# Combine phase: the weighted sum of x1 and the two expert outputs moves from VectorE to TensorE, through diagonal weight matrices and PSUM

A Trainium2 kernel in raw Bass, reviewed for correctness before it was run.

## The reference

~~~python
import numpy as np
import jax
import jax.numpy as jnp
def _softmax(x, axis=-1):
    return jax.nn.softmax(x, axis=axis)
def _gelu(x):
    return jax.nn.gelu(x, approximate=True)
def _silu(x):
    return jax.nn.silu(x)
def _sigmoid(x):
    return jax.nn.sigmoid(x)
def _layernorm(x, axis=-1, eps=1e-05):
    m = jnp.mean(x, axis=axis, keepdims=True)
    v = jnp.var(x, axis=axis, keepdims=True)
    return (x - m) / jnp.sqrt(v + eps)
def _scatter_add(tgt, idx, src, axis=0):
    return tgt.at[idx].add(src)
def _segment_sum(src, seg, n):
    return jax.ops.segment_sum(src, seg, n)
kernel_name = 'mk_seq_postln_d1_jaxref_r4_78abd4'
def setup_inputs(seed: int=0):
    np.random.seed(seed)
    _w = jnp.asarray
    def _L0_attn_setup():
        import jax, jax.numpy as jnp
        import numpy as np
        N_HEAD = 16
        LATENT = 32
        def _rotate_half(x):
            xe = x[..., ::2]
            xo = x[..., 1::2]
            return jnp.stack((-xo, xe), axis=-1).reshape(x.shape)
        def _rope_tables(T, latent_dim, dtype):
            inv_freq = 1.0 / 10000.0 ** (jnp.arange(0, latent_dim, 2, dtype=jnp.float32) / latent_dim)
            t = jnp.arange(T, dtype=jnp.float32)
            freqs = jnp.outer(t, inv_freq)
            cos = jnp.repeat(jnp.cos(freqs), 2, axis=-1)[:, :latent_dim]
            sin = jnp.repeat(jnp.sin(freqs), 2, axis=-1)[:, :latent_dim]
            return (cos.astype(dtype), sin.astype(dtype))
        key = jax.random.key(seed)
        ks = jax.random.split(key, 14)
        C = 256
        hd = C // N_HEAD
        L = LATENT
        s = 0.02
        return {'x': jax.random.normal(ks[0], (4, 512, C), jnp.float32), 'c_attn_w': jax.random.normal(ks[1], (3 * C, C), jnp.float32) * s, 'c_attn_b': jnp.zeros((3 * C,), jnp.float32), 'q2l_w': jax.random.normal(ks[2], (L, hd), jnp.float32) * s, 'q2l_b': jnp.zeros((L,), jnp.float32), 'kv2l_w': jax.random.normal(ks[3], (L, hd), jnp.float32) * s, 'kv2l_b': jnp.zeros((L,), jnp.float32), 'l2o_w': jax.random.normal(ks[4], (hd, L), jnp.float32) * s, 'l2o_b': jnp.zeros((hd,), jnp.float32), 'wqk_w': jax.random.normal(ks[5], (L, L), jnp.float32) * s, 'wqk_b': jnp.zeros((L,), jnp.float32), 'cproj_w': jax.random.normal(ks[6], (C, C), jnp.float32) * s, 'cproj_b': jnp.zeros((C,), jnp.float32)}
    _L0_attn_in = _L0_attn_setup()
    def _L0_ffn_setup():
        import jax, jax.numpy as jnp
        import numpy as np
        DIM = 256
        E = 8
        K = 2
        EPS = 1e-05
        def _ln(x, g, b):
            mu = jnp.mean(x, axis=-1, keepdims=True)
            var = jnp.mean(jnp.square(x - mu), axis=-1, keepdims=True)
            return (x - mu) * jax.lax.rsqrt(var + EPS) * g + b
        key = jax.random.key(seed)
        ks = jax.random.split(key, 8)
        H = 2 * DIM
        s_in = 1.0 / np.sqrt(DIM)
        s_h = 1.0 / np.sqrt(H)
        return {'x': jax.random.normal(ks[0], (2, 512, DIM), dtype=jnp.float32), 'gate_w': jax.random.uniform(ks[1], (DIM, E), minval=-s_in, maxval=s_in, dtype=jnp.float32), 'w1': jax.random.uniform(ks[2], (E, DIM, H), minval=-s_in, maxval=s_in, dtype=jnp.float32), 'b1': jax.random.uniform(ks[3], (E, H), minval=-s_in, maxval=s_in, dtype=jnp.float32), 'ln1_g': jnp.ones((E, H), dtype=jnp.float32), 'ln1_b': jnp.zeros((E, H), dtype=jnp.float32), 'w2': jax.random.uniform(ks[4], (E, H, DIM), minval=-s_h, maxval=s_h, dtype=jnp.float32), 'b2': jax.random.uniform(ks[5], (E, DIM), minval=-s_h, maxval=s_h, dtype=jnp.float32), 'ln_g': jnp.ones((DIM,), dtype=jnp.float32), 'ln_b': jnp.zeros((DIM,), dtype=jnp.float32)}
    _L0_ffn_in = _L0_ffn_setup()
    _d = {'L0_attn_x': _L0_attn_in['x'], 'L0_attn_c_attn_w': _L0_attn_in['c_attn_w'], 'L0_attn_c_attn_b': _L0_attn_in['c_attn_b'], 'L0_attn_q2l_w': _L0_attn_in['q2l_w'], 'L0_attn_q2l_b': _L0_attn_in['q2l_b'], 'L0_attn_kv2l_w': _L0_attn_in['kv2l_w'], 'L0_attn_kv2l_b': _L0_attn_in['kv2l_b'], 'L0_attn_l2o_w': _L0_attn_in['l2o_w'], 'L0_attn_l2o_b': _L0_attn_in['l2o_b'], 'L0_attn_wqk_w': _L0_attn_in['wqk_w'], 'L0_attn_wqk_b': _L0_attn_in['wqk_b'], 'L0_attn_cproj_w': _L0_attn_in['cproj_w'], 'L0_attn_cproj_b': _L0_attn_in['cproj_b'], 'L0_ffn_gate_w': _L0_ffn_in['gate_w'], 'L0_ffn_w1': _L0_ffn_in['w1'], 'L0_ffn_b1': _L0_ffn_in['b1'], 'L0_ffn_ln1_g': _L0_ffn_in['ln1_g'], 'L0_ffn_ln1_b': _L0_ffn_in['ln1_b'], 'L0_ffn_w2': _L0_ffn_in['w2'], 'L0_ffn_b2': _L0_ffn_in['b2'], 'L0_ffn_ln_g': _L0_ffn_in['ln_g'], 'L0_ffn_ln_b': _L0_ffn_in['ln_b']}
    _x0 = _d['L0_attn_x']
    _d['L0_attn_x'] = jax.random.normal(jax.random.fold_in(jax.random.key(seed), 1), (8, 1024, 256), dtype=_x0.dtype)
    del _x0
    return _d
def reference(L0_attn_x, L0_attn_c_attn_w, L0_attn_c_attn_b, L0_attn_q2l_w, L0_attn_q2l_b, L0_attn_kv2l_w, L0_attn_kv2l_b, L0_attn_l2o_w, L0_attn_l2o_b, L0_attn_wqk_w, L0_attn_wqk_b, L0_attn_cproj_w, L0_attn_cproj_b, L0_ffn_gate_w, L0_ffn_w1, L0_ffn_b1, L0_ffn_ln1_g, L0_ffn_ln1_b, L0_ffn_w2, L0_ffn_b2, L0_ffn_ln_g, L0_ffn_ln_b):
    def _L0_attn_ref(x, c_attn_w, c_attn_b, q2l_w, q2l_b, kv2l_w, kv2l_b, l2o_w, l2o_b, wqk_w, wqk_b, cproj_w, cproj_b):
        import jax, jax.numpy as jnp
        import numpy as np
        N_HEAD = 16
        LATENT = 32
        def _rotate_half(x):
            xe = x[..., ::2]
            xo = x[..., 1::2]
            return jnp.stack((-xo, xe), axis=-1).reshape(x.shape)
        def _rope_tables(T, latent_dim, dtype):
            inv_freq = 1.0 / 10000.0 ** (jnp.arange(0, latent_dim, 2, dtype=jnp.float32) / latent_dim)
            t = jnp.arange(T, dtype=jnp.float32)
            freqs = jnp.outer(t, inv_freq)
            cos = jnp.repeat(jnp.cos(freqs), 2, axis=-1)[:, :latent_dim]
            sin = jnp.repeat(jnp.sin(freqs), 2, axis=-1)[:, :latent_dim]
            return (cos.astype(dtype), sin.astype(dtype))
        B, T, C = x.shape
        H = N_HEAD
        hd = C // H
        L = q2l_w.shape[0]
        qkv = x @ c_attn_w.T + c_attn_b
        q, k, v = jnp.split(qkv, 3, axis=2)
        def heads(t):
            return t.reshape(B, T, H, hd).transpose(0, 2, 1, 3)
        q, k, v = (heads(q), heads(k), heads(v))
        q_lat = q @ q2l_w.T + q2l_b
        k_lat = k @ kv2l_w.T + kv2l_b
        v_lat = v @ kv2l_w.T + kv2l_b
        cos, sin = _rope_tables(T, L, x.dtype)
        cos = cos[None, None]
        sin = sin[None, None]
        q_lat = q_lat * cos + _rotate_half(q_lat) * sin
        k_lat = k_lat * cos + _rotate_half(k_lat) * sin
        q_for_k = q_lat @ wqk_w.T + wqk_b
        att = jnp.einsum('bhql,bhkl->bhqk', q_for_k, k_lat) * L ** (-0.5)
        causal = jnp.tril(jnp.ones((T, T), dtype=bool))
        att = jnp.where(causal[None, None], att, -jnp.inf)
        att = jax.nn.softmax(att, axis=-1)
        y_lat = jnp.einsum('bhqk,bhkl->bhql', att, v_lat)
        y = y_lat @ l2o_w.T + l2o_b
        y = y.transpose(0, 2, 1, 3).reshape(B, T, C)
        return y @ cproj_w.T + cproj_b
    def _L0_ffn_ref(x, gate_w, w1, b1, ln1_g, ln1_b, w2, b2, ln_g, ln_b):
        import jax, jax.numpy as jnp
        import numpy as np
        DIM = 256
        E = 8
        K = 2
        EPS = 1e-05
        def _ln(x, g, b):
            mu = jnp.mean(x, axis=-1, keepdims=True)
            var = jnp.mean(jnp.square(x - mu), axis=-1, keepdims=True)
            return (x - mu) * jax.lax.rsqrt(var + EPS) * g + b
        shape = x.shape
        xf = x.reshape(-1, shape[-1])
        gates = jax.nn.softmax(xf @ gate_w, axis=-1)
        topw, topi = jax.lax.top_k(gates, K)
        topw = topw / jnp.sum(topw, axis=-1, keepdims=True)
        combine = jnp.sum(topw[:, :, None] * jax.nn.one_hot(topi, E, dtype=xf.dtype), axis=1)
        h = jnp.einsum('td,edh->teh', xf, w1) + b1
        h = _ln(h, ln1_g, ln1_b)
        h = jax.nn.gelu(h, approximate=False)
        y = jnp.einsum('teh,ehd->ted', h, w2) + b2
        out = jnp.einsum('ted,te->td', y, combine)
        out = _ln(out + xf, ln_g, ln_b)
        return out.reshape(shape)
    x = L0_attn_x
    x = _layernorm(x + _L0_attn_ref(x, L0_attn_c_attn_w, L0_attn_c_attn_b, L0_attn_q2l_w, L0_attn_q2l_b, L0_attn_kv2l_w, L0_attn_kv2l_b, L0_attn_l2o_w, L0_attn_l2o_b, L0_attn_wqk_w, L0_attn_wqk_b, L0_attn_cproj_w, L0_attn_cproj_b), axis=-1)
    x = _layernorm(x + _L0_ffn_ref(x, L0_ffn_gate_w, L0_ffn_w1, L0_ffn_b1, L0_ffn_ln1_g, L0_ffn_ln1_b, L0_ffn_w2, L0_ffn_b2, L0_ffn_ln_g, L0_ffn_ln_b), axis=-1)
    return x
_drawn_inputs = setup_inputs
def setup_inputs(seed=0):
    import zlib
    import numpy as np
    out = dict(_drawn_inputs(seed))
    spreads = {'L0_attn_c_attn_b': (0.0, 0.8),
     'L0_attn_q2l_b': (0.0, 0.8),
     'L0_attn_kv2l_b': (0.0, 0.8),
     'L0_attn_l2o_b': (0.0, 0.1),
     'L0_attn_wqk_b': (0.0, 0.8),
     'L0_attn_cproj_b': (0.0, 0.1),
     'L0_ffn_ln1_g': (1.0, 0.2),
     'L0_ffn_ln1_b': (0.0, 0.569),
     'L0_ffn_ln_g': (1.0, 0.2),
     'L0_ffn_ln_b': (0.0, 0.1)}
    factors = {'L0_attn_c_attn_w': 8.0,
     'L0_attn_q2l_w': 8.0,
     'L0_attn_kv2l_w': 8.0,
     'L0_attn_l2o_w': 7.786,
     'L0_attn_wqk_w': 8.0,
     'L0_ffn_b1': 6.037,
     'L0_ffn_b2': 5.949}
    for name, (base, spread) in spreads.items():
        noise = np.random.default_rng([zlib.crc32(name.encode()), seed]).standard_normal(out[name].shape)
        drawn = base * np.exp(spread * noise) if base else spread * noise
        out[name] = jnp.asarray(drawn.astype(out[name].dtype))
    for name, factor in factors.items():
        out[name] = (out[name] * factor).astype(out[name].dtype)
    return out
~~~

## The kernel before

This version passed the check below.

Parts that the change does not touch are left out, as marked.

~~~python
from contextlib import ExitStack
import numpy as np
import concourse.bass as bass
from concourse import mybir
F32, F32R, BF16 = mybir.dt.float32, mybir.dt.float32r, mybir.dt.bfloat16
I32, U32 = mybir.dt.int32, mybir.dt.uint32
ACT = mybir.ActivationFunctionType
ALU = mybir.AluOpType
AX_X = mybir.AxisListType.X
P = 128
B, T, C = 8, 1024, 256
NH, HD, L = 16, 16, 32
HG = P // L
GROUPS = NH // HG
KC = C // P
TB = T // P
HALF = 512
E, H = 8, 512
FC = H // P
TILES = B * TB
MAX_TILES = 2 * TILES + E
HALF_TILES = MAX_TILES // 2
CG = 4
BF16_BITS = ("mask", "before", "ones")
EPS = 1e-5
NEG = -1e30
STEPS = [(0, (0, 1)), (0, (2, 3)), (1, (0, 1)), (1, (2, 3)), (1, (4, 5)), (1, (6, 7))]
DIAG_STEPS = (0, 1, 4, 5)
UNITS = GROUPS * B
VW = HD + 1
def weight_phase(nc, dram, wts, consts, lat_dram):
    with ExitStack() as ctx:
        sb = lambda name, shape, dt=F32: ctx.enter_context(nc.sbuf_tensor(name, shape, dt))
        sem = lambda name: ctx.enter_context(nc.semaphore(name))
# ... lines 35 to 50 left out
        lat_ps = [ctx.enter_context(nc.psum_tensor(f"lat_ps{i}", [P, HALF], F32)) for i in range(4)]
        vo_ps = [ctx.enter_context(nc.psum_tensor(f"vo_ps{i}", [P, HALF], F32)) for i in range(2)]
        m_ps = ctx.enter_context(nc.psum_tensor("m_ps", [P, HALF], F32))
        b_ps = ctx.enter_context(nc.psum_tensor("b_ps", [P, HALF], F32))
# ... lines 55 to 106 left out
        def _(dve):
# ... lines 108 to 112 left out
            nc.vector.tensor_scalar(vo_b[:].rearrange("p i c -> p (i c)"), b_ps[:, 2 * P:4 * P], lo_b[:, 0:1], None,
                                    ALU.add).then_inc(vo_b_ready, 1)
            for kc in range(KC):
                for side in range(2):
# ... lines 117 to 128 left out
            dve.wait_ge(zb_done, 1)
            nc.vector.tensor_tensor(wts["z_bias"][:], m_ps[:, 0:C], cproj_b[:], ALU.add).then_inc(split, 1)
            dve.wait_ge(split, 1)
PLACES = {
# ... lines 133 to 138 left out
def attention_phase(nc, dram, wts, consts, lat_dram, inv_dram, x1_dram, logits_dram):
    with ExitStack() as ctx:
        sb = lambda name, shape, dt=F32: ctx.enter_context(nc.sbuf_tensor(name, shape, dt))
        sem = lambda name: ctx.enter_context(nc.semaphore(name))
# ... lines 143 to 170 left out
        ring = [ctx.enter_context(nc.psum_tensor(f"ring{i}", [P, HALF], F32)) for i in range(4)]
        sc = [ctx.enter_context(nc.psum_tensor(f"scores_T{i}", [P, HALF], F32)) for i in range(3)]
        o_ps = ctx.enter_context(nc.psum_tensor("o_ps", [P, HALF], F32))
# ... lines 174 to 244 left out
        RING = ("S", "U", "WQ", "MT", "C", "ZT", "G", "V")
# ... lines 246 to 263 left out
        def _(sp):
            for it in items:
# ... lines 266 to 280 left out
                elif kind == "STACK":
# ... lines 282 to 288 left out
                    for i, src in enumerate(((hi[0], hi[0], u[0]), (hi[1], u[1], hi[1]))[side]):
                        sp.dma_start(dst[L * i:L * i + L].bitcast(F32), src[:, cols]).then_inc(stacked[side][part], 16)
                elif kind == "MD":
                    for i, (src, signal) in enumerate(((max_hi, max_hi_ready), (max_lo, max_lo_ready))):
# ... lines 293 to 328 left out
        def _(pe):
            for it in items:
# ... lines 331 to 336 left out
                if kind == "B":
# ... lines 338 to 344 left out
                    for j, (kb, q0, w, cols) in enumerate(blocks):
                        if t + j >= 3:
                            pe.wait_ge(exp_done, t + j - 2)
                        nc.tensor.matmul(sc[(t + j) % 3][:, HALF - w:HALF], k_stack[:, n % 2, h, P * kb:P * kb + P],
                                         q_stack[c][:, row_buf(n, c), h, q0 - HALF * c:q0 - HALF * c + w],
                                         start=True, stop=True).then_inc(sc_full, 1)
                elif kind == "PV":
                    s, j = it[2:]
# ... lines 353 to 363 left out
                    for h in range(HG):
                        last = nc.tensor.matmul(o_ps[32 * h:32 * h + VW, q0 - HALF * c:HALF],
                                                v_ones[:, b % 2, kb, HG * g + h, :], probs[:, s % 2, h, cols],
                                                start=kb == 0, stop=kb == 4 * c + 3)
                    last.then_inc(pv_done, 1)
                elif kind == "V":
                    if it[2] == 0:
                        pe.wait_ge(x_lo_ready, KC * (n + 1))
                    for j in range(2):
# ... lines 373 to 375 left out
                        for i, (a, w_, kc) in enumerate(terms):
                            last = nc.tensor.matmul(out[:, C * j:C * j + C], a[:, kc, t], w_[:, kc, :],
                                                    start=i == 0, stop=i == 5)
                    last.then_inc(ring_full, 1)
                elif kind == "U":
                    side, part = it[2:]
# ... lines 382 to 386 left out
                    for i, (w_, a, kc) in enumerate(terms):
                        last = nc.tensor.matmul(out[:], lat_w[:, kc, side, w_, :], a[:, kc, cols],
                                                start=i == 0, stop=i == 5)
                    last.then_inc(ring_full, 1)
                elif kind == "WQ":
                    part = it[2]
                    pe.wait_ge(rope_done[0], 2 * n + part + 1)
                    nc.tensor.matmul(out[:], wts["wqk"][:], u[0][:, HALF * part:HALF * part + HALF],
                                     start=True, stop=True).then_inc(ring_full, 1)
                elif kind == "S":
                    h, qb, part = it[2:]
# ... lines 398 to 405 left out
                    nc.tensor.matmul(out[:, 0:k1 - k0], q_stack[qb // 4][0:3 * L, row_buf(n, qb // 4), h, P * (qb % 4):P * (qb % 4) + P],
                                     k_stack[0:3 * L, n % 2, h, k0:k1], start=True, stop=True).then_inc(ring_full, 1)
                elif kind == "MT":
                    pe.wait_ge(max_taken, 48 * n + 48)
                    nc.tensor.transpose(out[0:HG * TB, 0:P], neg_max[:, n % 2, :],
                                        consts["ident"][:]).then_inc(ring_full, 1)
                elif kind == "C":
                    tb = it[2]
                    if tb == 0:
                        pe.wait_ge(y_ready, 2 * n + 2)
                    for i in range(2):
                        last = nc.tensor.matmul(out[:, 0:C], y_T[:, i, P * tb:P * tb + P], wts["cproj"][:, i, :],
                                                start=i == 0, stop=i == 1)
                    last.then_inc(ring_full, 1)
                elif kind == "ZT":
                    tb = it[2]
                    pe.wait_ge(x1_ready, TB * n + tb + 1)
                    for kc in range(KC):
                        last = nc.tensor.transpose(out[:, P * kc:P * kc + P], z[:, tb, P * kc:P * kc + P],
                                                   consts["ident"][:])
                    last.then_inc(ring_full, 1)
                elif kind == "G":
                    tb = it[2]
                    pe.wait_ge(z_T_ready, TB * n + tb + 1)
                    for kc in range(KC):
                        last = nc.tensor.matmul(out[:, 0:E], z_T[:, tb % 2, P * kc:P * kc + P],
                                                wts["gate"][:, kc, :], start=kc == 0, stop=kc == KC - 1)
                    last.then_inc(ring_full, 1)
        @block.scalar
        def _(act):
            for it in items:
# ... lines 437 to 463 left out
                elif kind == "KH":
                    cols = slice(HALF * it[2], HALF * it[2] + HALF)
                    act.wait_ge(rope_done[1], 2 * n + it[2] + 1)
                    nc.scalar.activation(hi[1][:, cols].bitcast(F32R), u[1][:, cols],
                                         ACT.Identity).then_inc(k_hi_ready, 1)
                elif kind == "MT":
                    act.wait_ge(ring_full, place + 1)
                    if n:
                        act.wait_ge(max_row, 64 * n)
                    nc.scalar.activation(max_hi[:], src[0:HG * TB, 0:P], ACT.Identity).then_inc(max_hi_ready, 1)
                elif kind == "OE":
                    c = it[2]
# ... lines 476 to 479 left out
                    if n == 0 and c == 0:
                        act.wait_ge(consts_set, 3)
                    nc.scalar.activation(o_sb[:, HALF * c:HALF * c + HALF], o_ps[:], ACT.Identity).then_inc(o_moved, 1)
                elif kind == "V":
                    i = it[2]
# ... lines 485 to 487 left out
                    nc.scalar.activation(v_ones[:, n % 2, 2 * i:2 * i + 2, :, 0:HD],
                                         src[:].rearrange("p (t h d) -> p t h d", t=2, h=NH),
                                         ACT.Identity).then_inc(v_ready, 1)
                elif kind == "ZT":
                    tb = it[2]
                    act.wait_ge(ring_full, place + 1)
                    if TB * n + tb >= 2:
                        act.wait_ge(logits_ready, TB * n + tb - 1)
                    nc.scalar.activation(z_T[:, tb % 2, :], src[:, 0:C], ACT.Identity).then_inc(z_T_ready, 1)
        @block.vector
        def _(dve):
            nc.vector.memset(v_ones[:], 1.0).then_inc(consts_set, 1)
            nc.vector.memset(o_ps[:], 0.0).then_inc(consts_set, 1)
            for it in items:
# ... lines 502 to 515 left out
                elif kind == "QL":
# ... lines 517 to 520 left out
                    nc.vector.scalar_tensor_tensor(out=u[0][:, cols].bitcast(F32R), in0=src[:],
                                                   scalar=wts["q_bias"][:, 0:1], in1=hi[0][:, cols],
                                                   op0=ALU.add, op1=ALU.subtract).then_inc(q_lo_ready, 1)
                elif kind == "KL":
                    part = it[2]
# ... lines 526 to 529 left out
                elif kind == "S":
# ... lines 531 to 534 left out
                    if qb >= 4 and part == 0:
                        nc.vector.tensor_reduce(neg_part[:, n % 2, col], src[:], AX_X, ALU.max,
                                                negate=True).then_inc(max_taken, 1)
                    else:
                        if part == 1:
# ... lines 540 to 553 left out
                elif kind == "C":
# ... lines 555 to 557 left out
                    if tb == 0:
                        dve.wait_ge(z_biased, n + 1)
                    nc.vector.tensor_tensor(z[:, tb, :], src[:, 0:C], z[:, tb, :], ALU.add).then_inc(z_ready, 1)
                    dve.wait_ge(z_ready, done)
                    nc.vector.bn_stats(z_stats[:, tb, :], z[:, tb, :]).then_inc(stats_ready, 1)
                    dve.wait_ge(stats_ready, done)
                    nc.vector.bn_aggr(z_mv[:, tb, :], z_stats[:, tb, :]).then_inc(mv_ready, 1)
                elif kind == "NX":
# ... lines 566 to 568 left out
                    nc.vector.tensor_scalar(z[:, tb, :], z[:, tb, :], z_mv[:, tb, 0:1], z_rstd[:, tb:tb + 1],
                                            ALU.subtract, ALU.mult).then_inc(x1_ready, 1)
                elif kind == "G":
                    tb = it[2]
                    dve.wait_ge(ring_full, place + 1)
                    if tb == 0 and n:
                        dve.wait_ge(logits_stored, 16 * n)
                    nc.vector.tensor_copy(logits[:, tb, :], src[:, 0:E]).then_inc(logits_ready, 1)
        @block.gpsimd
        def _(pool):
# ... lines 579 to 583 left out
            for it in items:
                kind, n = it[:2]
                if kind == "ROPE":
# ... lines 587 to 589 left out
                    if op == 0:
                        pool.wait_ge(rot_loaded[s], 32 * n + 32)
                        nc.gpsimd.tensor_tensor(u[s][:, cols], u[s][:, cols], consts["cos"][:, cols],
                                                ALU.mult).then_inc(cos_done[s], 1)
                    elif op == 1:
                        nc.gpsimd.tensor_tensor(u_rot[s][:, cols], u_rot[s][:, cols], consts["sin"][:, cols],
                                                ALU.mult).then_inc(sin_done[s], 1)
                    else:
                        pool.wait_ge(cos_done[s], done)
                        pool.wait_ge(sin_done[s], done)
                        nc.gpsimd.tensor_tensor(u[s][:, cols], u[s][:, cols], u_rot[s][:, cols],
                                                ALU.add).then_inc(rope_done[s], 1)
                elif kind == "B":
                    s, h = it[2:]
# ... lines 604 to 609 left out
                elif kind == "Y":
                    pool.wait_ge(inv_spread, 16 * n + 16)
                    pool.wait_ge(packed, 64 * n + 64)
                    pair = n % GROUPS // 2
                    nc.gpsimd.tensor_tensor(y_T[:, pair, :], y_T[:, pair, :], inv_rep[:], ALU.mult).then_inc(y_ready, 1)
                elif kind == "ZB":
                    pool.wait_ge(res_loaded, 16 * n + 16)
                    nc.gpsimd.tensor_tensor(z[:], z[:], wts["z_bias"][:].unsqueeze(1).to_broadcast([P, TB, C]),
                                            ALU.add).then_inc(z_biased, 1)
                elif kind == "NORM":
                    pool.wait_ge(mv_ready, TB * n + TB)
                    nc.gpsimd.tensor_scalar(z_ve[:], z_mv[:, :, 1], EPS, None, ALU.add).then_inc(ve_ready, 1)
                    pool.wait_ge(ve_ready, n + 1)
                    nc.gpsimd.tensor_tensor(z_rstd[:], z_ve[:], half[:], ALU.pow).then_inc(rstd_ready, 1)
def routing_phase(nc, dram, logits_dram, experts, routes, token_of_slot):
    with ExitStack() as ctx:
        sb = lambda name, shape, dt=F32: ctx.enter_context(nc.sbuf_tensor(name, shape, dt))
        sem = lambda name: ctx.enter_context(nc.semaphore(name))
# ... lines 628 to 652 left out
        within_ps = ctx.enter_context(nc.psum_tensor("within_ps", [P, HALF], F32))
        count_ps = ctx.enter_context(nc.psum_tensor("count_ps", [P, HALF], F32))
        tok_ps = ctx.enter_context(nc.psum_tensor("tok_ps", [P, HALF], F32))
# ... lines 656 to 694 left out
        def _(pe):
# ... lines 696 to 698 left out
            nc.tensor.matmul(within_ps[:], before[:], flat, start=True, stop=True)
            nc.tensor.matmul(count_ps[:], ones[:], flat, start=True, stop=True).then_inc(counted, 1)
            pe.wait_ge(tok_f_ready, 1)
            for a in range(2):
                last = nc.tensor.transpose(tok_ps[:, HALF_TILES * a:HALF_TILES * (a + 1)], tok_f[:, a, :],
                                           routes["ident"][0:HALF_TILES, 0:HALF_TILES])
            last.then_inc(tok_turned, 1)
        @block.scalar
        def _(act):
            act.wait_ge(diff_ready, 1)
            nc.scalar.activation(tmp1[:], tmp1[:], ACT.Exp).then_inc(exp_ready, 1)
            for i, (w, e) in enumerate(parts):
                act.wait_ge(w_loaded[i % 2], 16 * (i // 2 + 1))
                nc.scalar.activation(of_expert(experts[w + "_hi"], e), w_raw[i % 2][:],
                                     ACT.Identity).then_inc(w_hi_ready, 1)
        @block.gpsimd
        def _(pool):
# ... lines 716 to 725 left out
        def _(dve):
# ... lines 727 to 751 left out
            nc.vector.tensor_tensor(routes["weight"][:, 1, :], routes["weight"][:, 0, :], tmp1[:],
                                    ALU.mult).then_inc(pos_ready, 1)
            dve.wait_ge(counted, 1)
            counts = count_ps[:].rearrange("p (t e) -> p t e", e=E)
# ... lines 756 to 805 left out
def expert_phase(nc, experts, routes, x1_rows, y_rows):
    with ExitStack() as ctx:
        sb = lambda name, shape, dt=F32: ctx.enter_context(nc.sbuf_tensor(name, shape, dt))
        sem = lambda name: ctx.enter_context(nc.semaphore(name))
# ... lines 810 to 821 left out
        ps = lambda name: [ctx.enter_context(nc.psum_tensor(f"{name}{a}", [P, HALF], F32)) for a in range(2)]
# ... lines 823 to 859 left out
        def _(pe):
            def expert(j):
                return pe.value_load(routes["expert"][0:1, j:j + 1], min_val=0, max_val=E - 1)
            for k in range(-3, MAX_TILES + 1):
                if tile(k):
# ... lines 865 to 867 left out
                    for f in range(FC):
                        last = nc.tensor.transpose(ht_ps[k % 2][:, P * f:P * f + P], h_norm[k % 2][:, P * f:P * f + P],
                                                   routes["ident"][:])
                    last.then_inc(ht_full, 1)
                if tile(k - 1):
                    j = k - 1
# ... lines 874 to 883 left out
                    nc.tensor.matmul(y_ps[j % 2][:, 0:C], routes["ones2"][:], experts["b"][:, bass.ds(e, 1), H:H + C],
                                     start=False, stop=True).then_inc(y_full, 1)
                if tile(k + 3):
                    j = k + 3
# ... lines 888 to 890 left out
                    for kc in range(KC):
                        last = nc.tensor.transpose(xt_ps[j % 2][:, P * kc:P * kc + P], x_in[j % 4][:, P * kc:P * kc + P],
                                                   routes["ident"][:])
                    last.then_inc(xt_full, 1)
                if tile(k + 2):
                    j = k + 2
# ... lines 897 to 904 left out
                    nc.tensor.matmul(h_ps[j % 2][:], routes["ones2"][:], experts["b"][:, bass.ds(e, 1), 0:H],
                                     start=False, stop=True).then_inc(h_full, 1)
        @block.scalar
        def _(act):
            for k in range(-3, MAX_TILES + 1):
                if tile(k):
# ... lines 911 to 915 left out
                    for i, part in enumerate(pairs):
                        for f in range(part.start, part.stop):
                            nc.scalar.activation(g[k % 2][:, f, :], ht_ps[k % 2][:, P * f:P * f + P], ACT.Gelu,
                                                 bias=experts["ln1_b"][:, f, bass.ds(e, 1)],
                                                 scale=experts["ln1_g"][:, f, bass.ds(e, 1)]).then_inc(g_done, 1)
                        act.wait_ge(g_done, FC * k + part.stop)
                        nc.scalar.activation(g_hi[k % 2][:, part, :], g[k % 2][:, part, :],
                                             ACT.Identity).then_inc(g_hi_ready, 1)
                if tile(k - 1):
                    j = k - 1
                    act.wait_ge(y_full, j + 1)
                    if j >= 2:
                        act.wait_ge(y_stored[j % 2], 16 * (j // 2))
                    nc.scalar.activation(y_out[j % 2][:], y_ps[j % 2][:, 0:C], ACT.Identity).then_inc(y_ready, 1)
                if tile(k + 3):
                    j = k + 3
# ... lines 932 to 934 left out
                    nc.scalar.activation(x_hi[j % 2][:].rearrange("p k t -> p (k t)"), xt_ps[j % 2][:, 0:C],
                                         ACT.Identity).then_inc(xe_hi_ready, 1)
        @block.vector
        def _(dve):
            nc.vector.memset(routes["minus_half"][:], -0.5).then_inc(half_set, 1)
            def split_g(k, i):
                part = pairs[i]
                dve.wait_ge(g_hi_ready, 2 * k + i + 1)
                nc.vector.tensor_tensor(g_lo[k % 2][:, part, :], g[k % 2][:, part, :],
                                        g_hi[k % 2][:, part, :].bitcast(F32), ALU.subtract).then_inc(g_lo_ready, 1)
            for k in range(-3, MAX_TILES + 1):
                if tile(k + 2):
                    j = k + 2
                    dve.wait_ge(xe_hi_ready, j + 1)
                    nc.vector.tensor_tensor(x_lo[j % 2][:].rearrange("p k t -> p (k t)"), xt_ps[j % 2][:, 0:C],
                                            x_hi[j % 2][:].rearrange("p k t -> p (k t)").bitcast(F32),
                                            ALU.subtract).then_inc(xe_lo_ready, 1)
                if tile(k + 1):
                    j = k + 1
                    dve.wait_ge(h_full, j + 1)
                    nc.vector.bn_stats(h_stats[j % 2][:], h_ps[j % 2][:]).then_inc(stats_done, 1)
                    dve.wait_ge(stats_done, j + 1)
                    nc.vector.bn_aggr(h_mv[j % 2][:], h_stats[j % 2][:]).then_inc(mv_done, 1)
                    dve.wait_ge(mv_done, j + 1)
                    nc.vector.tensor_scalar(h_ve[j % 2][:], h_mv[j % 2][:, 1:2], EPS, None, ALU.add).then_inc(ve_done, 1)
                if tile(k):
                    split_g(k, 0)
                if tile(k + 1):
                    j = k + 1
                    dve.wait_ge(rstd_done, j + 1)
                    if j >= 2:
                        dve.wait_ge(ht_full, j - 1)
                    nc.vector.tensor_scalar(h_norm[j % 2][:], h_ps[j % 2][:], h_mv[j % 2][:, 0:1], h_rstd[j % 2][:, 0:1],
                                            ALU.subtract, ALU.mult).then_inc(h_norm_ready, 1)
                if tile(k):
                    split_g(k, 1)
def combine_phase(nc, dram, routes, x1_dram, y_rows, out):
    with ExitStack() as ctx:
        sb = lambda name, shape, dt=F32: ctx.enter_context(nc.sbuf_tensor(name, shape, dt))
        sem = lambda name: ctx.enter_context(nc.semaphore(name))
        n_groups = TILES // CG
        y = [[sb(f"y{k}_{a}", [P, CG, C]) for a in range(3)] for k in range(2)]
        x1 = [sb(f"x1_{a}", [P, CG, C]) for a in range(3)]
        xb = [sb(f"xb_{a}", [P, CG, C]) for a in range(2)]
        f = [sb(f"f_{a}", [P, CG, C]) for a in range(2)]
        v = [sb(f"v_{a}", [P, CG, C]) for a in range(2)]
        o = [sb(f"o_{a}", [P, CG, C]) for a in range(2)]
        g_rep, b_rep = sb("ln_g_rep", [P, C]), sb("ln_b_rep", [P, C])
        stats = sb("c_stats", [P, 2, CG, 6])
        mv = sb("c_mv", [P, 2, 2, CG, 2])
        ve = sb("c_ve", [P, 2, CG])
        sd = sb("c_sd", [P, 2, CG])
        guess, err = sb("c_guess", [P, 2, CG]), sb("c_err", [P, 2, CG])
        rstd = sb("c_rstd", [P, 2, 2, CG])
        nmr = sb("c_nmr", [P, 2, CG])
        gb_loaded = sem("gb_loaded")
        x1_loaded = [sem(f"x1_loaded{a}") for a in range(3)]
        y_loaded = [sem(f"y_loaded{a}") for a in range(3)]
        xb_ready, mixed_one, mixed = sem("xb_ready"), sem("mixed_one"), sem("mixed")
        stats_done = [sem("c_stats_done0"), sem("c_stats_done1")]
        mv_done = [sem("c_mv_done0"), sem("c_mv_done1")]
        ve_done = [sem("c_ve_done0"), sem("c_ve_done1")]
        sd_done = [sem("c_sd_done0"), sem("c_sd_done1")]
        guessed = [sem("c_guessed0"), sem("c_guessed1")]
        rstd_done = [sem("c_rstd_done0"), sem("c_rstd_done1")]
        scaled, v_done, nmr_done, out_ready = sem("c_scaled"), sem("v_done"), sem("nmr_done"), sem("out_ready")
        stored = [sem("stored0"), sem("stored1")]
        tiles_of = lambda m: m.rearrange("(n t p) c -> n p t c", t=CG, p=P)
        block = ctx.enter_context(nc.Block())
        @block.sync
        def _(sp):
            sp.dma_start(g_rep[:], dram["ln_g"]).then_inc(gb_loaded, 16)
            sp.dma_start(b_rep[:], dram["ln_b"]).then_inc(gb_loaded, 16)
            for n in range(n_groups + 3):
                if n < n_groups:
                    if n >= 3:
                        sp.wait_ge(mixed_one, CG * (n - 2))
                        sp.wait_ge(xb_ready, n - 2)
                    sp.dma_start(x1[n % 3][:], tiles_of(x1_dram)[n]).then_inc(x1_loaded[n % 3], 16)
                if n >= 3:
                    m = n - 3
                    sp.wait_ge(out_ready, CG * (m + 1))
                    sp.dma_start(tiles_of(out)[m], o[m % 2][:]).then_inc(stored[m % 2], 16)
            for a in range(2):
                sp.wait_ge(stored[a], 16 * n_groups // 2)
        @block.gpsimd
        def _(pool):
            pool.wait_ge(gb_loaded, 32)
            def add_bias(n):
                pool.wait_ge(x1_loaded[n % 3], 16 * (n // 3 + 1))
                if n >= 2:
                    pool.wait_ge(v_done, CG * (n - 1))
                nc.gpsimd.tensor_tensor(xb[n % 2][:], x1[n % 3][:], b_rep[:].unsqueeze(1).to_broadcast([P, CG, C]),
                                        ALU.add).then_inc(xb_ready, 1)
            for n in range(n_groups + 1):
                if n < n_groups:
                    if n >= 3:
                        pool.wait_ge(mixed, CG * (n - 2))
                    for t in range(CG):
                        for k in range(2):
                            nc.gpsimd.indirect_dma_start(
                                y[k][n % 3][:, t, :], None, y_rows,
                                bass.IndirectOffsetOnAxis(routes["slot"][:, k, CG * n + t:CG * n + t + 1], 0)
                            ).then_inc(y_loaded[n % 3], 16)
                if n >= 1:
                    add_bias(n - 1)
        @block.vector
        def _(dve):
            def first(n):
                a, d = n % 3, n % 2
                dve.wait_ge(x1_loaded[a], 16 * (n // 3 + 1))
                dve.wait_ge(y_loaded[a], 16 * 2 * CG * (n // 3 + 1))
                for t in range(CG):
                    j = CG * n + t
                    nc.vector.scalar_tensor_tensor(out=f[d][:, t, :], in0=y[0][a][:, t, :],
                                                   scalar=routes["weight"][:, 0, j:j + 1], in1=x1[a][:, t, :],
                                                   op0=ALU.mult, op1=ALU.add).then_inc(mixed_one, 1)
                for t in range(CG):
                    j = CG * n + t
                    dve.wait_ge(mixed_one, CG * n + t + 1)
                    nc.vector.scalar_tensor_tensor(out=f[d][:, t, :], in0=y[1][a][:, t, :],
                                                   scalar=routes["weight"][:, 1, j:j + 1], in1=f[d][:, t, :],
                                                   op0=ALU.mult, op1=ALU.add).then_inc(mixed, 1)
                moments(0, n, f[d], mixed)
            def moments(i, n, src, signal):
                d = n % 2
                for t in range(CG):
                    dve.wait_ge(signal, CG * n + t + 1)
                    nc.vector.bn_stats(stats[:, i, t, :], src[:, t, :]).then_inc(stats_done[i], 1)
                for t in range(CG):
                    dve.wait_ge(stats_done[i], CG * n + t + 1)
                    nc.vector.bn_aggr(mv[:, i, d, t, :], stats[:, i, t, :]).then_inc(mv_done[i], 1)
                dve.wait_ge(mv_done[i], CG * n + CG)
                nc.vector.tensor_scalar(ve[:, i, :], mv[:, i, d, :, 1], EPS, None, ALU.add).then_inc(ve_done[i], 1)
            def invert(i, n):
                dve.wait_ge(sd_done[i], n + 1)
                nc.vector.reciprocal(guess[:, i, :], sd[:, i, :]).then_inc(guessed[i], 1)
                dve.wait_ge(guessed[i], 3 * n + 1)
                nc.vector.tensor_tensor(err[:, i, :], ve[:, i, :], guess[:, i, :], ALU.mult).then_inc(guessed[i], 1)
                dve.wait_ge(guessed[i], 3 * n + 2)
                nc.vector.scalar_tensor_tensor(out=err[:, i, :], in0=err[:, i, :], scalar=-0.5, in1=guess[:, i, :],
                                               op0=ALU.mult, op1=ALU.mult).then_inc(guessed[i], 1)
                dve.wait_ge(guessed[i], 3 * n + 3)
                nc.vector.scalar_tensor_tensor(out=rstd[:, i, n % 2, :], in0=err[:, i, :], scalar=1.5,
                                               in1=guess[:, i, :], op0=ALU.add, op1=ALU.mult).then_inc(rstd_done[i], 1)
            def second(n):
                d = n % 2
                for t in range(CG):
                    nc.vector.scalar_tensor_tensor(out=v[d][:, t, :], in0=f[d][:, t, :], scalar=mv[:, 0, d, t, 0:1],
                                                   in1=g_rep[:], op0=ALU.subtract, op1=ALU.mult).then_inc(scaled, 1)
                dve.wait_ge(rstd_done[0], n + 1)
                dve.wait_ge(xb_ready, n + 1)
                for t in range(CG):
                    dve.wait_ge(scaled, CG * n + t + 1)
                    nc.vector.scalar_tensor_tensor(out=v[d][:, t, :], in0=v[d][:, t, :],
                                                   scalar=rstd[:, 0, d, t:t + 1], in1=xb[d][:, t, :],
                                                   op0=ALU.mult, op1=ALU.add).then_inc(v_done, 1)
                moments(1, n, v[d], v_done)
            def third(n):
                d = n % 2
                invert(1, n)
                dve.wait_ge(rstd_done[1], n + 1)
                nc.vector.scalar_tensor_tensor(out=nmr[:, d, :], in0=mv[:, 1, d, :, 0], scalar=-1.0,
                                               in1=rstd[:, 1, d, :], op0=ALU.mult, op1=ALU.mult).then_inc(nmr_done, 1)
            dve.wait_ge(gb_loaded, 32)
            for n in range(n_groups + 1):
                if n < n_groups:
                    if n >= 2:
                        dve.wait_ge(v_done, CG * (n - 1))
                        dve.wait_ge(sd_done[0], n)
                    first(n)
                if n >= 1:
                    third(n - 1)
                if n < n_groups:
                    invert(0, n)
                    if n >= 2:
                        dve.wait_ge(out_ready, CG * (n - 1))
                    second(n)
        @block.scalar
        def _(act):
            def root(i, n):
                act.wait_ge(ve_done[i], n + 1)
                nc.scalar.activation(sd[:, i, :], ve[:, i, :], ACT.Sqrt).then_inc(sd_done[i], 1)
            for n in range(n_groups + 1):
                if n < n_groups:
                    if n >= 1:
                        act.wait_ge(rstd_done[0], n)
                    root(0, n)
                if n >= 1:
                    m, d = n - 1, (n - 1) % 2
                    act.wait_ge(nmr_done, m + 1)
                    if m >= 2:
                        act.wait_ge(stored[d], 16 * (m // 2))
                    for t in range(CG):
                        nc.scalar.activation(o[d][:, t, :], v[d][:, t, :], ACT.Identity,
                                             bias=nmr[:, d, t:t + 1], scale=rstd[:, 1, d, t:t + 1]).then_inc(out_ready, 1)
                if n < n_groups:
                    root(1, n)
def attention_weights(ctx, nc, routes):
    sb = lambda name, shape, dt=F32: ctx.enter_context(nc.sbuf_tensor(name, shape, dt))
    wts = {"lat_bias": sb("lat_bias", [P, 2, GROUPS]), "vo_hi": sb("vo_hi", [P, KC, C], F32R),
           "vo_lo": sb("vo_lo", [P, KC, C], F32R), "wqk": sb("wqk", [P, P]), "q_bias": sb("q_bias", [P, 1]),
           "cproj": sb("cproj_w", [P, KC, C]), "z_bias": sb("z_bias", [P, C]), "gate": sb("gate_w", [P, KC, E])}
    consts = {"cos": sb("cos", [P, T]), "sin": sb("sin", [P, T]), "ident": routes["ident"],
              "mask": sb("mask", [P, HALF], BF16)}
    return wts, consts
def build(nc, dram, out):
    dram = {k: ap.bitcast(BF16) if k in BF16_BITS else ap for k, ap in dram.items()}
    x1 = nc.dram_tensor("x1", (B, T, C), F32).ap()
    logits = nc.dram_tensor("gate_logits", (B, TB, P, E), F32).ap()
    token_of_slot = nc.dram_tensor("token_of_slot", (MAX_TILES * P, 1), I32).ap()
    y_rows = nc.dram_tensor("y_rows", (MAX_TILES * P, C), F32).ap()
    lat = nc.dram_tensor("lat_split", (GROUPS, P, KC, 2, 2, P), F32).ap()
    inv = nc.dram_tensor("inv_sums", (UNITS, HG, T), F32).ap()
    with ExitStack() as ctx:
        sb = lambda name, shape, dt=F32: ctx.enter_context(nc.sbuf_tensor(name, shape, dt))
        routes = {"ident": sb("ident", [P, P])}
        with ExitStack() as attention:
            wts, consts = attention_weights(attention, nc, routes)
            weight_phase(nc, dram, wts, consts, lat)
            attention_phase(nc, dram, wts, consts, lat, inv, x1, logits)
        routes.update({"weight": sb("weight", [P, 2, TILES]), "slot": sb("slot", [P, 2, TILES], I32)})
        with ExitStack() as ffn:
            sb = lambda name, shape, dt=F32: ffn.enter_context(nc.sbuf_tensor(name, shape, dt))
            routes.update({"expert": sb("expert", [1, MAX_TILES], I32), "token": sb("token", [P, 2, HALF_TILES], I32),
                           "ones2": sb("ones2", [P, P], F32R), "rows2": sb("rows2", [P, P]), "minus_half": sb("minus_half", [P, 1])})
            experts = {"w1_hi": sb("w1_hi", [P, E, KC * H], F32R), "w1_lo": sb("w1_lo", [P, E, KC * H], F32R),
# ... lines 1162 to 1187 left out
def rope_tables():
# ... lines 1189 to 1191 left out
    sin = np.repeat(np.sin(freq), 2, axis=1).T * np.tile(np.array([-1, 1], np.float32), L // 2)[:, None]
# ... lines 1193 to 1201 left out
def layouts(i):
# ... lines 1203 to 1213 left out
    d = {
# ... lines 1215 to 1221 left out
        "kvb_rep": rows(np.repeat(np.tile(a["L0_attn_kv2l_b"], 8)[:, None], P, 1)),
        "lo_b": np.tile(a["L0_attn_l2o_b"], 8)[:, None],
# ... lines 1224 to 1230 left out
def kernel(**inputs):
# ... lines 1232 to 1235 left out
    dram = {k: nc.dram_tensor("in_" + k, v.shape, mybir.dt.from_np(v.dtype), kind="ExternalInput").ap()
            for k, v in arrays.items()}
    out = nc.dram_tensor("out", (B, T, C), F32, kind="ExternalOutput").ap()
# ... lines 1239 to 1242 left out
~~~

## The change

The combine phase forms f = x1 + w0·y0 + w1·y1 for each token tile. This version takes that sum off VectorE: ScalarE scales the identity by each routing weight to build `diag`. TensorE then accumulates ident·x1, diag0·y0 and diag1·y1 into PSUM. VectorE takes its layer-norm statistics and its scaling pass straight from PSUM, with three rotating group slots of two banks each.

~~~diff
--- before.py
+++ after.py
@@ -975,9 +975,9 @@
         n_groups = TILES // CG
         y = [[sb(f"y{k}_{a}", [P, CG, C]) for a in range(3)] for k in range(2)]
         x1 = [sb(f"x1_{a}", [P, CG, C]) for a in range(3)]
         xb = [sb(f"xb_{a}", [P, CG, C]) for a in range(2)]
-        f = [sb(f"f_{a}", [P, CG, C]) for a in range(2)]
+        diag = [sb(f"diag_{a}", [P, CG, 2, P]) for a in range(2)]
         v = [sb(f"v_{a}", [P, CG, C]) for a in range(2)]
         o = [sb(f"o_{a}", [P, CG, C]) for a in range(2)]
         g_rep, b_rep = sb("ln_g_rep", [P, C]), sb("ln_b_rep", [P, C])
         stats = sb("c_stats", [P, 2, CG, 6])
@@ -986,12 +986,15 @@
         sd = sb("c_sd", [P, 2, CG])
         guess, err = sb("c_guess", [P, 2, CG]), sb("c_err", [P, 2, CG])
         rstd = sb("c_rstd", [P, 2, 2, CG])
         nmr = sb("c_nmr", [P, 2, CG])
-        gb_loaded = sem("gb_loaded")
+        f_ps = [[ctx.enter_context(nc.psum_tensor(f"f_ps{a}_{i}", [P, HALF], F32)) for i in range(CG // 2)]
+                for a in range(3)]
+        f = lambda n, t: f_ps[n % 3][t // 2][:, C * (t % 2):C * (t % 2) + C]
+        gb_loaded, diag_ready = sem("gb_loaded"), sem("diag_ready")
         x1_loaded = [sem(f"x1_loaded{a}") for a in range(3)]
         y_loaded = [sem(f"y_loaded{a}") for a in range(3)]
-        xb_ready, mixed_one, mixed = sem("xb_ready"), sem("mixed_one"), sem("mixed")
+        xb_ready, mixed = sem("xb_ready"), sem("mixed")
         stats_done = [sem("c_stats_done0"), sem("c_stats_done1")]
         mv_done = [sem("c_mv_done0"), sem("c_mv_done1")]
         ve_done = [sem("c_ve_done0"), sem("c_ve_done1")]
         sd_done = [sem("c_sd_done0"), sem("c_sd_done1")]
@@ -1007,9 +1010,9 @@
             sp.dma_start(b_rep[:], dram["ln_b"]).then_inc(gb_loaded, 16)
             for n in range(n_groups + 3):
                 if n < n_groups:
                     if n >= 3:
-                        sp.wait_ge(mixed_one, CG * (n - 2))
+                        sp.wait_ge(mixed, CG * (n - 2))
                         sp.wait_ge(xb_ready, n - 2)
                     sp.dma_start(x1[n % 3][:], tiles_of(x1_dram)[n]).then_inc(x1_loaded[n % 3], 16)
                 if n >= 3:
                     m = n - 3
@@ -1037,31 +1040,31 @@
                                 bass.IndirectOffsetOnAxis(routes["slot"][:, k, CG * n + t:CG * n + t + 1], 0)
                             ).then_inc(y_loaded[n % 3], 16)
                 if n >= 1:
                     add_bias(n - 1)
+        @block.tensor
+        def _(pe):
+            for n in range(n_groups):
+                pe.wait_ge(x1_loaded[n % 3], 16 * (n // 3 + 1))
+                pe.wait_ge(diag_ready, 2 * CG * (n + 1))
+                pe.wait_ge(y_loaded[n % 3], 16 * 2 * CG * (n // 3 + 1))
+                if n >= 3:
+                    pe.wait_ge(scaled, CG * (n - 2))
+                for t in range(CG):
+                    nc.tensor.matmul(f(n, t), routes["ident"][:], x1[n % 3][:, t, :], start=True, stop=False)
+                    for k in range(2):
+                        last = nc.tensor.matmul(f(n, t), diag[n % 2][:, t, k, :], y[k][n % 3][:, t, :],
+                                                start=False, stop=k == 1)
+                    last.then_inc(mixed, 1)
         @block.vector
         def _(dve):
             def first(n):
-                a, d = n % 3, n % 2
-                dve.wait_ge(x1_loaded[a], 16 * (n // 3 + 1))
-                dve.wait_ge(y_loaded[a], 16 * 2 * CG * (n // 3 + 1))
-                for t in range(CG):
-                    j = CG * n + t
-                    nc.vector.scalar_tensor_tensor(out=f[d][:, t, :], in0=y[0][a][:, t, :],
-                                                   scalar=routes["weight"][:, 0, j:j + 1], in1=x1[a][:, t, :],
-                                                   op0=ALU.mult, op1=ALU.add).then_inc(mixed_one, 1)
-                for t in range(CG):
-                    j = CG * n + t
-                    dve.wait_ge(mixed_one, CG * n + t + 1)
-                    nc.vector.scalar_tensor_tensor(out=f[d][:, t, :], in0=y[1][a][:, t, :],
-                                                   scalar=routes["weight"][:, 1, j:j + 1], in1=f[d][:, t, :],
-                                                   op0=ALU.mult, op1=ALU.add).then_inc(mixed, 1)
-                moments(0, n, f[d], mixed)
+                moments(0, n, lambda t: f(n, t), mixed)
             def moments(i, n, src, signal):
                 d = n % 2
                 for t in range(CG):
                     dve.wait_ge(signal, CG * n + t + 1)
-                    nc.vector.bn_stats(stats[:, i, t, :], src[:, t, :]).then_inc(stats_done[i], 1)
+                    nc.vector.bn_stats(stats[:, i, t, :], src(t)).then_inc(stats_done[i], 1)
                 for t in range(CG):
                     dve.wait_ge(stats_done[i], CG * n + t + 1)
                     nc.vector.bn_aggr(mv[:, i, d, t, :], stats[:, i, t, :]).then_inc(mv_done[i], 1)
                 dve.wait_ge(mv_done[i], CG * n + CG)
@@ -1079,18 +1082,18 @@
                                                in1=guess[:, i, :], op0=ALU.add, op1=ALU.mult).then_inc(rstd_done[i], 1)
             def second(n):
                 d = n % 2
                 for t in range(CG):
-                    nc.vector.scalar_tensor_tensor(out=v[d][:, t, :], in0=f[d][:, t, :], scalar=mv[:, 0, d, t, 0:1],
+                    nc.vector.scalar_tensor_tensor(out=v[d][:, t, :], in0=f(n, t), scalar=mv[:, 0, d, t, 0:1],
                                                    in1=g_rep[:], op0=ALU.subtract, op1=ALU.mult).then_inc(scaled, 1)
                 dve.wait_ge(rstd_done[0], n + 1)
                 dve.wait_ge(xb_ready, n + 1)
                 for t in range(CG):
                     dve.wait_ge(scaled, CG * n + t + 1)
                     nc.vector.scalar_tensor_tensor(out=v[d][:, t, :], in0=v[d][:, t, :],
                                                    scalar=rstd[:, 0, d, t:t + 1], in1=xb[d][:, t, :],
                                                    op0=ALU.mult, op1=ALU.add).then_inc(v_done, 1)
-                moments(1, n, v[d], v_done)
+                moments(1, n, lambda t: v[d][:, t, :], v_done)
             def third(n):
                 d = n % 2
                 invert(1, n)
                 dve.wait_ge(rstd_done[1], n + 1)
@@ -1114,9 +1117,20 @@
         def _(act):
             def root(i, n):
                 act.wait_ge(ve_done[i], n + 1)
                 nc.scalar.activation(sd[:, i, :], ve[:, i, :], ACT.Sqrt).then_inc(sd_done[i], 1)
+            def diagonals(n):
+                if n >= 2:
+                    act.wait_ge(mixed, CG * (n - 1))
+                for t in range(CG):
+                    for k in range(2):
+                        j = CG * n + t
+                        nc.scalar.activation(diag[n % 2][:, t, k, :], routes["ident"][:], ACT.Identity,
+                                             scale=routes["weight"][:, k, j:j + 1]).then_inc(diag_ready, 1)
+            diagonals(0)
             for n in range(n_groups + 1):
+                if n + 1 < n_groups:
+                    diagonals(n + 1)
                 if n < n_groups:
                     if n >= 1:
                         act.wait_ge(rstd_done[0], n)
                     root(0, n)
~~~

## The check

The check is the build for the chip, then a run in the instruction-level simulator with its race detector on. The run must end, and the outputs must be finite and agree with the reference within bounds. The ways it can end:

A. it passes
B. a data race: two accesses to the same memory (SBUF, PSUM or DRAM) that nothing orders, a PSUM bank conflict among them
C. a semaphore race: a wait that different increments can meet, or an increment or clear that is not ordered with a wait and can change what the wait sees
D. deadlock or hang: instructions wait on each other for ever, whether the build finds the cycle, the simulator stops, or the run times out
E. NaN or inf turns up in an output or on the way
F. wrong values: finite, but they differ from the reference by more than the check allows
G. a read of memory that was never written or still holds another tile's data, or an access out of bounds
H. the build refuses the kernel: no space, an operand or instruction that the hardware rules do not allow, or a check of the builder such as low-precision accumulation
I. the chip stops the program with an error

## The review, before the run

**Space and shapes.** `diag` takes 4·2·128·4 B = 4 KiB per slot and two slots, exactly what `f_` took. `f_ps` is 3 × 2 = 6 banks of the 8, and earlier phases hold their PSUM in their own ExitStacks. Each output is [128, 256] fp32, half a bank. Operands are all F32, as in the existing "C" matmuls. `bn_stats` from PSUM already occurs on `h_ps`. `scalar_tensor_tensor` has one PSUM input, with `g_rep` in SBUF. Safe.

**Accumulation bits.** Each tile is `start=True`, then two `start=False` matmuls, finished before the next tile begins. The `start=True` of t=1 clears the bits of the whole bank, but tile 0's group is closed and its data stay. The old "V" item does the same with two halves of one bank. Safe.

**`diag` reuse.** `diagonals(n)` waits `mixed >= CG * (n - 1)`, which is every matmul of group n-2, the last user of `diag[n % 2]`. PE waits `diag_ready >= 2 * CG * (n + 1)`, and ScalarE makes 8 increments per group. Safe.

**`y`, `x1` reuse.** SP and Pool wait `mixed >= CG * (n - 2)`, all of group n-3. SP also waits `xb_ready` for Pool's read of `x1`. Each `x1_loaded` and `y_loaded` semaphore has only one group in flight per slot, and PE waits for the full 16 or 128 increments. Safe.

**PSUM slot reuse.** PE waits `scaled >= CG * (n - 2)` before group n, so group n-3's `second` has read `f_ps[n % 3]`. Its `bn_stats` came earlier, through the `mv_done` wait. Group n+1 uses other banks. Safe across groups.

**Deadlock.** In trip n, ScalarE's `diagonals(n + 1)` needs PE group n-1. Its diagonals were issued earlier, and its `scaled` wait needs only group n-4. VectorE's `first(n)` needs diagonals issued in ScalarE's trip n-1, which follows `root(1, n-2)`; `second(n-2)` feeds that. No cycle appears.

**Numerics.** Identity and diagonal products are plain fp32. Off-diagonal zeros multiply finite rows, because every token's slot names a written row. `ident` and `weight` are allocated in the outer context and still live.

**Least trusted place: two tiles share a bank, but the signal is per tile.** `f(n, t)` is `f_ps[n % 3][t // 2][:, C * (t % 2):...]`, so t=0 and t=1 are two halves of one bank, and t=2 and t=3 of another. PE does `last.then_inc(mixed, 1)` after each t and goes straight on to t+1. VectorE waits `dve.wait_ge(signal, CG * n + t + 1)` and at once runs `bn_stats` on `src(t)`.

Take n=0. VectorE has only `gb_loaded` behind it and sits waiting on `mixed >= 1`. When tile 0's third matmul completes, `mixed` becomes 1 and VectorE reads columns 0:256 of `f_ps0_0`. Meanwhile TensorE issues tile 1's three matmuls into columns 256:512 of the same bank, on all 128 partitions. No line orders that read against those writes: PE has no wait inside its t loop, and VectorE does not wait for `mixed >= 2`. The same happens for t=2 against t=3, in every group.

The bytes are disjoint, so a byte-range check would find nothing. The Trainium skill's PSUM page, however, states that TensorE writing and VectorE reading one bank in the same 32-partition quadrant collide, even at disjoint columns. The hardware raises an error and does not arbitrate, and the ordering must be by bank.

The old SBUF `f` had no such limit, so per-tile signalling was fine there. Other visible TensorE loops that fill a bank in pieces ("V", "ZT", `ht_ps`, `xt_ps`) signal once, after the last piece. A cure would be to wait for the odd tile of each pair before reading either half, or to give each concurrently used tile its own bank.

Chances: A 17%, B 73%, C 2%, D 2%, E 1%, F 2%, G 1%, H 1%, I 1%.

Forecast: B.

## The result

The version failed with a data race.

~~~text
PsumBankConflict: PSUM bank conflict (core 0): DVE READ(f_ps0_0) and the earlier PE WRITE(f_ps0_0) both use PSUM bank 0, partitions 0-31, and nothing orders them: the earlier instruction is PE instruction #9816 and engine DVE is only synchronized with PE instructions through #9813. Two engines may not access one 2048-byte PSUM bank within the same 32-partition quadrant at the same time, reads included and whether or not their bytes overlap (here partitions 0-127 on PE and 0-127 on DVE): the bank is one single-ported RAM per partition and the hardware does not arbitrate. On trn2 the NEFF runs to completion and NRT reports TRAINIUM_NC_ERROR_TYPE_PSUM_COLLISION (NRT_EXEC_COMPLETED_WITH_ERR, code 1004), a colliding read can return corrupted data and a colliding Activation or DVE write is mostly dropped; measured for every pairing of a PE write, an Activation read or write and a DVE read or write in one block, clean across quadrants and across banks. Order the two with a semaphore wait, or put them on different banks. (neuron-cc's scheduler fences such pairs, in a pass concourse does not run; Tile serializes the accesses to each PSUM bank.)
Prior Instruction I-50774 :  PE Matmult out=[dt.float32@f_ps0_0_set+256:[[512, 128], [1, 256]]] in=[dt.float32@y1_0_set+256:[[1024, 128], [1, 256]], dt.float32@diag_0_set+384:[[1024, 128], [1, 128]]] start_tensor_calc=False stop_tensor_calc=True tile_size=(128, 128) tile_position=(0, 0)  update:S[mixed]++1
Current Instruction I-51023 : DVE BNStats wait:S[mixed]>=1 out=[dt.float32@c_stats_set:[[48, 128], [1, 6]]] in=[dt.float32@f_ps0_0_set:[[512, 128], [1, 256]]]  update:S[c_stats_done0]++1
~~~

## The repair

A later version passed the same check. Against the failing version:

~~~diff
--- before.py
+++ after.py
@@ -1056,19 +1056,19 @@
                                                 start=False, stop=k == 1)
                     last.then_inc(mixed, 1)
         @block.vector
         def _(dve):
             def first(n):
                 moments(0, n, lambda t: f(n, t), mixed)
             def moments(i, n, src, signal):
                 d = n % 2
                 for t in range(CG):
-                    dve.wait_ge(signal, CG * n + t + 1)
+                    dve.wait_ge(signal, CG * n + (t + 1, t // 2 * 2 + 2)[i == 0])
                     nc.vector.bn_stats(stats[:, i, t, :], src(t)).then_inc(stats_done[i], 1)
                 for t in range(CG):
                     dve.wait_ge(stats_done[i], CG * n + t + 1)
                     nc.vector.bn_aggr(mv[:, i, d, t, :], stats[:, i, t, :]).then_inc(mv_done[i], 1)
                 dve.wait_ge(mv_done[i], CG * n + CG)
                 nc.vector.tensor_scalar(ve[:, i, :], mv[:, i, d, :, 1], EPS, None, ALU.add).then_inc(ve_done[i], 1)
             def invert(i, n):
                 dve.wait_ge(sd_done[i], n + 1)
                 nc.vector.reciprocal(guess[:, i, :], sd[:, i, :]).then_inc(guessed[i], 1)
~~~

## Why

**The fault.** `f = lambda n, t: f_ps[n % 3][t // 2][:, C * (t % 2):C * (t % 2) + C]` puts two token tiles in each [128, 512] fp32 tensor, which is one 2 KiB PSUM bank. The handover, however, is per tile. TensorE runs three matmuls per tile, does `last.then_inc(mixed, 1)` and continues with the next tile without a wait. VectorE does `dve.wait_ge(signal, CG * n + t + 1)` and then runs `bn_stats` on that tile. For even t, the reader may start while TensorE still writes the other half of the same bank.

**The arithmetic of the message.**
- The VectorE instruction is a `BNStats` with `wait:S[mixed]>=1`, reading `f_ps0_0` from offset 0. With `CG * n + t + 1` = 1, this is n=0, t=0.
- The TensorE instruction writes `f_ps0_0_set+256` and reads `y1_0_set+256` and `diag_0_set+384`. A tile takes 2·128 = 256 elements of `diag`, so 384 = 256 + 128 is t=1, k=1. It is the last matmul of tile 1.
- VectorE is synchronized with TensorE through #9813, and the writer is #9816. The gap of three is the three matmuls of tile 1.

`mixed >= 1` therefore covers tile 0 and nothing of tile 1. No other wait closes the gap. ScalarE's wait on `mixed` in `diagonals` reaches group n-2 at most, and the waits of SP and Pool reach group n-3. The columns 0:256 and 256:512 do not overlap, but the message judges by bank and 32-partition quadrant, and both sides use partitions 0-127.

The same holds by the code for t=2 against t=3 and for every later group. The run stopped at the first case, so those later pairs are read from the code only.

**The repair.** One line changes:

`dve.wait_ge(signal, CG * n + (t + 1, t // 2 * 2 + 2)[i == 0])`

For i=0, t=0 and t=1 now wait for `CG * n + 2`, and t=2 and t=3 wait for `CG * n + 4`. Both tiles of a bank are then complete before either half is read. While VectorE reads the first bank, TensorE writes the second bank or a later group's banks.

For i=1 the wait stays at t + 1. Its source is `v` in SBUF and its signal is `v_done`, which VectorE itself raises, so the bank rule does not apply.

This cures the fault rather than hiding it: the ordering that was missing now exists. The later reads in `second(n)` need no new wait, since they follow the `CG * n + 4` wait in VectorE's own order. The next writer of the same banks is group n+3, which already waits on `scaled`.

**What has nothing to do with it.** The accumulation flags, the `diag` double buffer, the `y` and `x1` reuse waits and the `scaled` wait are unchanged in the version that passes.

**Not settled.** How much time the later wait costs is not shown. Giving each tile a bank of its own with three group slots would need 12 banks, and a partition has 8. With two group slots it would need all 8; that is not run.

## On a chip

Yes, it would do harm wherever the read and the writes overlap in time. The Trainium skill's PSUM page records that a TensorE write and a VectorE read of one bank and quadrant, disjoint columns included, raise PSUM_COLLISION (status 1004), and that colliding reads mostly return wrong data, here wrong layer-norm statistics. The code lets TensorE start the next tile's matmuls at the moment it releases VectorE, but this kernel's timing on a chip is not shown.

## The review in hindsight

The review named the fault and the letter. The deciding step was to turn `t // 2` and `C * (t % 2)` into banks, and then to compare the grain of the signal with the grain of the bank: "two tiles share a bank, but the signal is per tile". It then worked group 0 with `mixed` at 1 and asked which line would hold TensorE back or make VectorE wait for 2. It found none. The message shows exactly that pair, with the writer at tile 1.

It also noted that disjoint bytes do not help, and it compared the new loop with "V", "ZT", `ht_ps` and `xt_ps`, which signal once, after the last piece. That comparison could have raised the question without any knowledge of the rule's details.

The first cure it proposed, to wait for the odd tile of each pair before reading either half, is what the repair does. The places it called safe were left alone by the repair, and the repaired version passed. No real flaw shows.

## What to carry to other kernels

When an intermediate moves from SBUF to PSUM, count how many tiles share a 2 KiB bank and check that each handover semaphore covers the whole bank, not just the tile about to be read. Disjoint columns are no protection: an engine that reads one half while TensorE writes the other conflicts on every quadrant both touch. For each wait, write down the last matmul it covers and look for later writes to the same bank that nothing holds back.
